# A change to a kernel

A Trainium2 kernel in raw Bass. Each change is traced through the code before it is run; then its result is given, and at the end why.

## The inputs

The reference program's inputs, by name, type and shape:

~~~text
x: float32 [12500, 256]
src: int32 [200000]
dst: int32 [200000]
L0_gnn_eps: float32 [1]
L0_gnn_W1: float32 [256, 512]
L0_gnn_b1: float32 [512]
L0_gnn_W2: float32 [512, 256]
L0_gnn_b2: float32 [256]
L0_gnn_gamma: float32 [256]
L0_gnn_beta: float32 [256]
L0_ffn_gate_w: float32 [256, 8]
L0_ffn_gate_b: float32 [8]
L0_ffn_w1: float32 [8, 256, 1024]
L0_ffn_b1: float32 [8, 1024]
L0_ffn_w2: float32 [8, 1024, 256]
L0_ffn_b2: float32 [8, 256]
~~~

## The kernel

This version passes the check below. Parts that the changes do not touch are left out, as marked.

~~~python
import itertools
import math
from contextlib import ExitStack
from dataclasses import dataclass
import numpy as np
import concourse.bass as bass
from concourse import mybir
ALU = mybir.AluOpType
ACT = mybir.ActivationFunctionType
AX = mybir.AxisListType
RMAX = bass.bass_isa.ReduceOp.max
F32 = mybir.dt.float32
# ... lines 13 to 16 left out
D = 256
# ... lines 18 to 25 left out
QT = 4
QN = QT * P
NQ = -(-N // QN)
# ... lines 29 to 64 left out
R5 = 5
# ... lines 66 to 96 left out
def closed_before(group):
    return max([0] + [QN * (q + 1) for q, (it, r) in AT.items() if it * RG + r <= group])
# ... lines 99 to 107 left out
def walk(engine, stages, count, ring):
# ... lines 109 to 114 left out
    with engine.Fori(1, count // ring - 1) as it:
        for j in range(ring):
            for stage, lag in stages:
                stage(it * ring + j - lag, (j - lag) % ring, it if j >= lag else it - 1)
    for s in range(count - ring, count + max(lag for _, lag in stages)):
        step(s)
def wait_count(engine, sem, value, register, step=1):
    if isinstance(value, int):
        engine.wait_ge(sem, value)
    else:
        engine.wait_ge(sem, register)
        engine.reg_add(register, register, step)
def counter(engine, name, start):
    register = engine.alloc_register(name)
    engine.reg_mov(register, start)
    return register
def at(q, n=1):
    return bass.ds(q * n, n)
def kernel_program(nc, x, src, dst, src_tail, dst_tail, eps, W1, b1, W2, b2, gamma, beta, gate_w, gate_b,
                   w1, xb1, w2, xb2, out):
    table = nc.dram_tensor("table", (P, NB, 2 * D), F16, kind="Internal").ap()
# ... lines 136 to 138 left out
    with ExitStack() as whole:
# ... lines 140 to 148 left out
        with ExitStack() as gnn:
            def hold(name, shape, dt):
                return gnn.enter_context(nc.sbuf_tensor(name, shape, dt))
            nodes = hold("nodes", [P, NQ, QT * D], F32)
# ... lines 153 to 155 left out
            with ExitStack() as edges:
# ... lines 157 to 159 left out
                plan = Plan(
                    cold=lend("cold", [P, NG * GT], F32), key=lend("key", [P, HT], F32), low=lend("low", [P, HT], F32),
# ... lines 162 to 172 left out
                with ExitStack() as signals:
                    norm = stage_norm(nc, signals, x, src, dst, src_tail, dst_tail, eps, b1, b2, gamma, beta, table,
                                      rows_of, targets, ident, epsc, nodes, plan, halves, w1f, w2f, W1s, W2s, b1s, b2s,
                                      gam, bet)
                    halves.taken = NG + HG
                    fixed = stage_edges(nc, norm, halves, table, rows_of, targets, buf, ident, nodes, plan, stats, w1f, w2f, W1, W2, W1s,
                                W2s, b1s, b2s)
            signals = whole.enter_context(ExitStack())
            route = stage_route(nc, signals, x, gate_w, gate_b, buf, out, ident, epsc, nodes, stats, gam, bet, w1, xb1, w2,
# ... lines 182 to 201 left out
        assert self.taken <= 4 * DK * F
        names = "abcd"[:len(shape)]
        return part.bitcast(dt).rearrange(f"p ({' '.join(names)}) -> p {' '.join(names)}",
                                          **dict(zip(names, shape)))
@dataclass
class Plan:
    cold: object
    key: object
    low: object
    words: object
    cols: object
    unit: object
    least: object
    above: object
    below: object
    upper: object
    lower: object
    general: object
    base: object
    iota: object
    ring: object
    selfs: object
    counts: object
@dataclass
class Norm:
    sync: object
    gpsimd: object
    scalar: object
    vector: object
    s_tab: object
    s_kept: object
    s_lo: object
    s_self: object
    s_plan: object
    s_id: object
def flat32(tensor):
    return tensor[:, :, :].rearrange("p a b -> p (a b)")
def stage_norm(nc, signals, x, src, dst, src_tail, dst_tail, eps, b1, b2, gamma, beta, table, rows_of, targets,
               ident, epsc, nodes, plan, halves, w1f, w2f, W1s, W2s, b1s, b2s, gam, bet):
    with ExitStack() as ctx:
        def sb(name, shape, dt):
            return ctx.enter_context(nc.sbuf_tensor(name, shape, dt))
        def sem(name):
            return signals.enter_context(nc.semaphore(name))
        xin = flat32(plan.counts).bitcast(F32)[:, 0:R5 * QT * D].rearrange("p (r t d) -> p r t d", r=R5, t=QT)
        src_all = flat32(w1f).bitcast(I32)[:, 0:EP]
        dsti = flat32(w2f).bitcast(I32)[:, 0:EP]
        ranges_of = flat32(w1f).bitcast(I32)[:, EP:EP + NP]
        pair = halves.lend(F16, R5, QT, 2 * D)
        st = halves.lend(F32, R5, QT, 6)
        mv = halves.lend(F32, R5, QT, 2)
        sd = halves.lend(F32, R5, QT)
        off = halves.lend(F32, R5, QT)
        rsl = halves.lend(F32, R5, QT)
        row_no = halves.lend(I32, EP)
        epsl = sb("n_epsl", [P, 1], F32)
        epsb = sb("n_epsb", [P, 1], F32)
        ends = sb("n_ends", [P, 2 * NP + 2 * HT], F32)
        most = sb("n_most", [P, 2 * NP + 2 * HT], F32)
        rest = flat32(plan.counts).bitcast(F32)[:, R5 * QT * D:]
        kone = rest[:, 0:HT]
        block = rest[:, HT:HT + 2 * NP].bitcast(I32).rearrange("p (a n) -> p a n", a=2)
        block8 = rest[:, HT + 2 * NP:HT + 2 * NP + 2 * NG].rearrange("p (a n) -> p a n", a=2)
        hot_min = flat32(W2s)[:, 0:HT]
        bound = flat32(W2s)[:, HT:HT + NG]
        gmin = flat32(W1s)[:, 0:HG]
        gmini = flat32(W1s).bitcast(I32)[:, HG:2 * HG]
        spans = flat32(W1s)[:, 2 * HG:2 * HG + NG]
        spani = flat32(W1s).bitcast(I32)[:, 2 * HG + NG:2 * HG + 2 * NG]
        blocki = flat32(W2s).bitcast(I32)[:, HT + NG:HT + 3 * NG].rearrange("p (a g) -> p a g", a=2)
        high = block[:, 0, 0:HT]
        WRONGS = (HT - 1, HG, HT - 16, NG, NU, 1, SINGLE)
        wrong = [ends[:, sum(WRONGS[:i]):sum(WRONGS[:i + 1])] for i in range(len(WRONGS))]
        worst = sb("n_worst", [P, 1], F32)
        ok = sb("n_ok", [P, 1], F32)
        okm1 = sb("n_okm1", [P, 1], F32)
        place = sb("n_place", [P, 1], F32)
        first = sb("n_first", [P, NU], F32)
        turnf = sb("n_turnf", [P, NU], I32)
        s_x = [sem(f"n_x{j}") for j in range(R5)]
        s_tab = [sem(f"n_tab{j}") for j in range(R5)]
# ... lines 283 to 297 stand in the diff
                else:
                    sp.dma_start(xin[:, j, :, :],
# ... lines 300 to 316 stand in the diff
                    load(it * R5 + j, j, it)
            sp.wait_ge(s_dst, 32)
            sp.dma_start(targets, dsti).then_inc(s_kept, 16)
            sp.wait_ge(s_rows, 1)
            sp.dma_start(rows_of, row_no[:, :]).then_inc(s_kept, 16)
            for q in range(NQ - R5, NQ):
                store(q - R5, q % R5, q // R5 - 1)
                load(q, q % R5, q // R5)
            for q in range(NQ - R5, NQ):
                store(q, q % R5, q // R5)
            for j in range(R5):
                sp.wait_ge(s_tab[j], 16 * (NQ // R5))
            sp.wait_ge(s_kept, 32)
        def norm_gpsimd(pool):
            nc.gpsimd.memset(src_all[:, EFULL:EP], 0).then_inc(s_pad, 1)
            nc.gpsimd.memset(dsti[:, EFULL:EP], PAD_DST).then_inc(s_pad, 1)
            nc.gpsimd.memset(epsl[:, :], EPS / X_SCALE**2).then_inc(s_epsc, 1)
            nc.gpsimd.memset(epsc[:, :], EPS).then_inc(s_const, 1)
            nc.gpsimd.memset(ident[:, :], 0.0).then_inc(s_id, 1)
            for a, b, least in BOUNDS:
                nc.gpsimd.memset(bound[:, a:b], float(least)).then_inc(s_const, 1)
            nc.gpsimd.iota(place[:, :], pattern=[[0, 1]], base=0, channel_multiplier=1,
                           allow_small_or_imprecise_dtypes=True).then_inc(s_const, 1)
            nc.gpsimd.iota(plan.base[:, :], pattern=[[P, NB]], base=0, channel_multiplier=0,
                           allow_small_or_imprecise_dtypes=True).then_inc(s_const, 1)
            nc.gpsimd.iota(plan.iota[:, :], pattern=[[1, KEY]], base=0, channel_multiplier=0,
                           allow_small_or_imprecise_dtypes=True).then_inc(s_const, 1)
            for half in range(2):
                nc.gpsimd.iota(plan.ring[:, half * P:(half + 1) * P], pattern=[[1, P]], base=0,
                               channel_multiplier=0, allow_small_or_imprecise_dtypes=True).then_inc(s_const, 1)
# ... lines 347 to 354 stand in the diff
            with nc.allow_non_contiguous_dma(reason="small vectors"):
                for tile, vector in ((b1s, b1), (b2s, b2), (gam, gamma), (bet, beta)):
                    act.dma_start(tile[:, :], vector.rearrange("(c p) -> p c", p=P)).then_inc(s_w, 16)
            def std(q, j, rnd):
                act.wait_ge(s_var, q + 1)
                nc.scalar.activation(sd[:, j, :], mv[:, j, :, 1], ACT.Sqrt, scale=1.0 / X_SCALE**2,
# ... lines 361 to 373 stand in the diff
            normed = counter(act, "n_normed", R5)
            walk(act, [(std, 0), (parts, 1)], NQ, R5)
            act.wait_ge(s_w, 64)
        def norm_vector(dve):
            dve.wait_ge(s_eps, 16)
# ... lines 379 to 384 stand in the diff
                ins.then_inc(s_rng, 1)
                dve.wait_ge(s_rng, link[0])
            def also(ins):
                link[0] += 1
                ins.then_inc(s_rng, 1)
            def stat(q, j, rnd):
                if isinstance(q, int) and q == NQ - 1:
                    dve.wait_ge(s_x[j], 16 * rnd + 32)
                else:
                    dve.wait_ge(s_x[j], rnd * 16 + 16)
                for t in range(QT):
                    ins = nc.vector.bn_stats(st[:, j, t, :], xin[:, j, t, :])
                ins.then_inc(s_stat, 1)
                wait_count(dve, s_stat, q + 1, stat_seen)
                for t in range(QT):
                    ins = nc.vector.bn_aggr(mv[:, j, t, :], st[:, j, t, :])
                ins.then_inc(s_var, 1)
            def norm(q, j, rnd):
                dve.wait_ge(s_std, q + 1)
                nc.vector.reciprocal(rsl[:, j, :], sd[:, j, :]).then_inc(s_rst, 1)
# ... lines 405 to 413 stand in the diff
            def extremes():
                dve.wait_ge(s_dst, 32)
                also(nc.vector.tensor_copy(plan.cold[:, :], dsti[:, HT:EP]))
                then(nc.vector.tensor_copy(ends[:, hot_to], dsti[:, 0:HT]))
                for tiles, a, b in ((ends[:, hot_to], 0, HT // PT), (plan.cold[:, :], HT // PT, NP)):
                    by_four = tiles.rearrange("p (g t) -> p g t", t=PT)
                    also(nc.vector.tensor_reduce(ends[:, a:b], by_four, AX.X, ALU.min))
                    also(nc.vector.tensor_reduce(ends[:, NP + a:NP + b], by_four, AX.X, ALU.max))
                dve.wait_ge(s_rng, link[0])
                also(nc.vector.tensor_scalar(ends[:, 0:NP], ends[:, 0:NP], -1.0, None, ALU.mult))
                then(nc.vector.tensor_scalar(ends[:, hot_from], ends[:, hot_to], -1.0, None, ALU.mult))
                dve.sem_inc(s_ends, 1)
            def sources():
                dve.wait_ge(s_src, 32)
                then(nc.vector.tensor_scalar(row_no[:, :], src_all, 7, None, ALU.arith_shift_right))
                also(nc.vector.tensor_copy(high, row_no[:, 0:HT]))
                then(nc.vector.scalar_tensor_tensor(out=plan.low[:, :], in0=row_no[:, 0:HT], scalar=-float(P),
                                                    in1=src_all[:, 0:HT], op0=ALU.mult, op1=ALU.add))
                then(nc.vector.tensor_scalar(src_all, src_all, float(NB), None, ALU.mult))
                then(nc.vector.scalar_tensor_tensor(out=row_no[:, :], in0=row_no[:, :], scalar=1.0 - NB * P,
                                                    in1=src_all, op0=ALU.mult, op1=ALU.add))
                dve.sem_inc(s_rows, 1)
                then(nc.vector.scalar_tensor_tensor(out=kone, in0=high, scalar=float(TW), in1=ends[:, hot_to],
                                                    op0=ALU.mult, op1=ALU.add))
            def windows():
                dve.wait_ge(s_most, 1)
                dve.wait_ge(s_const, CONSTS)
                hot_max = most[:, hot_to]
                then(nc.vector.tensor_scalar(hot_min, most[:, hot_from], -1.0, None, ALU.mult))
# ... lines 443 to 445 left out
                also(nc.vector.tensor_tensor(wrong[0], hot_max[:, 0:HT - 1], hot_min[:, 1:HT], ALU.subtract))
                for t0, n, g, g0 in PHASES:
                    also(nc.vector.scalar_tensor_tensor(
                        out=wrong[1][:, g0:g0 + n // g], in0=hot_max[:, t0 + g - 1:t0 + n:g], scalar=-float(TW - 1),
                        in1=hot_min[:, t0:t0 + n:g], op0=ALU.add, op1=ALU.subtract))
                also(nc.vector.scalar_tensor_tensor(out=wrong[2], in0=hot_max[:, 0:HT - 16], scalar=1.0,
                                                    in1=hot_min[:, 16:HT], op0=ALU.add, op1=ALU.subtract))
                for u in range(NU):
                    also(nc.vector.scalar_tensor_tensor(
                        out=wrong[4][:, u:u + 1], in0=hot_max[:, FIRST[u + 1] - 1:FIRST[u + 1]],
                        scalar=-float(P - 1), in1=hot_min[:, FIRST[u]:FIRST[u] + 1], op0=ALU.add,
                        op1=ALU.subtract))
                also(nc.vector.tensor_scalar(wrong[5], hot_max[:, HT - 1:HT], float(HOT_END - 1), None, ALU.subtract))
# ... lines 459 to 464 left out
                also(nc.vector.tensor_scalar(okm1[:, :], ok[:, :], 1.0, None, ALU.subtract))
# ... lines 466 to 468 left out
            def words():
# ... lines 470 to 484 left out
                then(nc.vector.tensor_tensor(spani, block8[:, 1, :], plan.least[:, :], ALU.subtract))
# ... lines 486 to 496 left out
                then(nc.vector.tensor_scalar(spans, spans, float(IDLE), None, ALU.subtract))
                also(nc.vector.tensor_scalar(plan.words[:, :], spans, ok[:, 0:1], float(IDLE), ALU.mult, ALU.add))
                for u in range(NU):
                    also(nc.vector.tensor_scalar(first[:, u:u + 1], hot_min[:, FIRST[u]:FIRST[u] + 1],
                                                 ok[:, 0:1], None, ALU.mult))
                dve.wait_ge(s_rng, link[0])
                then(nc.vector.tensor_copy(plan.unit[:, :], first[:, :]))
                then(nc.vector.tensor_scalar(turnf[:, :], plan.unit[:, :], P - 1, None, ALU.bitwise_and))
                then(nc.vector.tensor_scalar(plan.upper[:, :], turnf[:, :], place[:, 0:1], 1.0 / X_SCALE, ALU.is_le,
                                             ALU.mult))
                also(nc.vector.tensor_scalar(plan.lower[:, :], plan.upper[:, :], -1.0, 1.0 / X_SCALE, ALU.mult,
                                             ALU.add))
            def columns():
                for t0, n, g, g0 in PHASES:
                    for i in range(g):
                        also(nc.vector.tensor_tensor(kone[:, t0 + i:t0 + n:g], kone[:, t0 + i:t0 + n:g],
                                                     gmin[:, g0:g0 + n // g], ALU.subtract))
                dve.wait_ge(s_rng, link[0])
                also(nc.vector.tensor_scalar(plan.key[:, :], kone, ok[:, 0:1], okm1[:, 0:1], ALU.mult, ALU.add))
                also(nc.vector.tensor_scalar(plan.cold[:, :], plan.cold[:, :], ok[:, 0:1], okm1[:, 0:1], ALU.mult,
                                             ALU.add))
            def ranges(q, j, rnd):
                if not isinstance(q, int):
                    return
                if q == 3:
                    extremes()
                if q == 4:
                    sources()
            walk(dve, [(stat, 0), (norm, 1), (low, 2), (ranges, 0)], NQ, R5)
            windows()
            words()
            columns()
            dve.wait_ge(s_rng, link[0])
            dve.sem_inc(s_plan, 1)
        return Norm(norm_sync, norm_gpsimd, norm_scalar, norm_vector, s_tab, s_kept, s_lo, s_self, s_plan, s_id)
def stage_edges(nc, norm, halves, table, rows_of, targets, buf, ident, nodes, plan, stats, w1f, w2f, W1, W2, W1s, W2s, b1s,
                b2s):
    with ExitStack() as ctx:
        def sb(name, shape, dt):
            return ctx.enter_context(nc.sbuf_tensor(name, shape, dt))
        def psum(name, shape, dt):
            return ctx.enter_context(nc.psum_tensor(name, shape, dt))
        def sem(name):
            return ctx.enter_context(nc.semaphore(name))
        OR = 6
        BANKS = 4
        LAST = P * -(-(N - (NQ - 1) * QN) // P)
        ZR = 2
        ZEROS = NX * SLOTS // (P * ZR)
        COUNT_ZEROS = -(-HI * CW // (2 * ZR * ROW))
        OWN = 17
        part = flat32(w1f).bitcast(F16)[:, 0:2 * XK * 2 * D].rearrange("p (r k d) -> p r k d", r=2, k=XK)
        tall = flat32(w2f).bitcast(F16)[:, 0:OR * OH].rearrange("p (r c) -> p r c", r=OR)
        ranges_of = flat32(w1f).bitcast(I32)[:, EP:EP + NP]
        counts = plan.counts
        got = halves.lend(F16, RG, GT, 2 * D)
        idx = halves.lend(I32, 2, RG * GT)
        zero = halves.lend(F32, ZR * ROW)
        ends = list(itertools.accumulate((0, NX, NB, P // 2, P // 2)))
        assert ends[-1] <= ZR * ROW
        fixed = Fixed(zero[:, ends[0]:ends[1]], zero[:, ends[1]:ends[2]], zero[:, ends[2]:ends[3]].bitcast(F16),
                      zero[:, ends[3]:ends[4]].bitcast(F16))
        hot = halves.lend(F16, 2, GT, P)
        hT = sb("e_hT", [P, DK, QN], F32)
        some_rows = flat32(hT).bitcast(F16).rearrange("p (t d) -> p t d", t=PT)
        hrow = hT[:, :, :].rearrange("p k (t d) -> p (k t) d", d=D)
        mid = sb("e_mid", [P, H1C, QN], F32)
        rel = sb("e_rel", [P, 2, GT], F32)
# ... lines 565 to 586 left out
        blocks_of = nodes[:, :, :].rearrange("p q (t d) -> p (q t) d", d=D)
        def block_no(number):
            return at(nc.s_assert_within(number, 0, NB - 1, skip_runtime_bounds_check_because="stage_norm makes it"))
        def group_no(number):
            return at(nc.s_assert_within(number, 0, NG - 1, skip_runtime_bounds_check_because="an iteration's group"))
# ... lines 592 to 612 left out
        with nc.Block() as block:
            @block.sync
            def _(sp):
                norm.sync(sp)
# ... lines 617 to 621 left out
                sp.wait_ge(norm.s_plan, 1)
                with sp.If(general_rounds(sp) > 0):
                    with sp.Fori(0, general_rounds(sp)) as g:
                        sp.wait_ge(s_pfree, g + 1)
                        sp.dma_start(some[:, 0, :], rows_of[:, at(g, PT)]).then_inc(s_pin, 16)
                        sp.dma_start(some[:, 1, :], targets[:, at(g, PT)]).then_inc(s_pin, 16)
                def clear(n):
                    sp.dma_start(buf[at(n, P * ZR), :].rearrange("(p r) d -> p (r d)", p=P), zero[:, :]).then_inc(s_zeroed, 16)
# ... lines 630 to 647 left out
            def _(pool):
                norm.gpsimd(pool)
                pool.wait_ge(norm.s_kept, 32)
# ... lines 651 to 660 left out
                pinned = counter(pool, "pinned", 32)
                pool.wait_ge(norm.s_plan, 1)
                with pool.If(general_rounds(pool) > 0):
                    with pool.Fori(0, general_rounds(pool)):
# ... lines 665 to 671 left out
                done = counter(pool, "done", 2)
                free = counter(pool, "free", 1)
                have = [counter(pool, "have_even", 32), counter(pool, "have_odd", 16)]
                with pool.Fori(0, SINGLE // RG // 2):
# ... lines 676 to 682 left out
                with pool.Fori(0, (NG // RG - SINGLE // RG - 1) // 2):
# ... lines 684 to 705 left out
            def _(pe):
                turn = counter(pe, "turn", 1)
                pe.sem_inc(s_pfree, 1)
                pe.wait_ge(s_init, 1)
                pe.wait_ge(norm.s_plan, 1)
                pe.wait_ge(norm.s_id, 2)
                with pe.If(general_rounds(pe) > 0):
                    with pe.Fori(0, general_rounds(pe)) as g:
                        first, end_ = block_range(pe, pe.value_load(ranges_of[0:1, at(g)], min_val=0, max_val=1 << 14))
                        pe.wait_ge(s_pgot, g * (16 * PT) + 16 * PT)
                        with pe.Fori(first, end_):
# ... lines 717 to 742 left out
                def gathered(n, r):
                    word = pe.value_load(plan.words[0:1, at(n * RG + r)], min_val=0, max_val=1 << 21)
# ... lines 745 to 747 left out
                    with pe.Fori(0, left):
# ... lines 749 to 799 left out
                        for j in range(H1C):
                            ins = nc.tensor.matmul(up[:, c, 0:width], W2s[:, j, c * P:(c + 1) * P], mid[:, j, 0:width],
                                                   start=(j == 0), stop=(j == H1C - 1))
                    ins.then_inc(s_down, 1)
                def quad_steps(step):
                    if step in TURN_AT:
                        turn_rows(TURN_AT[step])
                    if step in UP_AT:
                        product_up(UP_AT[step])
                    if step in DOWN_AT:
                        product_down(DOWN_AT[step])
                pe.reg_mov(turn, SINGLE + 1)
                pe.wait_ge(s_w, 32)
                for n in range(NIT):
                    for r in range(RG):
                        for t in tiles_at(n, r):
                            count(t)
                        if n * RG + r < SINGLE:
                            gathered_once(n * RG + r)
                        elif n * RG + r < NG:
                            gathered(n, r)
                        for number in pieces_at(n, r):
                            piece(number)
                        quad_steps(n * RG + r)
                for step in LATE:
                    quad_steps(step)
                turn_rows(NQ - 1)
                product_up(NQ - 1, LAST)
                product_down(NQ - 1, LAST)
            @block.scalar
            def _(act):
                norm.scalar(act)
                act.wait_ge(norm.s_lo, NQ)
                act.wait_ge(norm.s_self, 1)
                for q in range(OWN):
                    nc.scalar.activation(nodes[:, q, :], nodes[:, q, :], ACT.Identity,
                                         scale=plan.selfs[:, 0:1]).then_inc(s_own, 1)
                def blank(u):
                    if u == 0:
                        act.wait_ge(s_zero, 1)
                    else:
                        act.wait_ge(s_used, u * (MIX * RG * PIECES + 1) + 2)
                    all_counts = counts[:, :, :].rearrange("p k c -> p (k c)").bitcast(F32)
                    for i in range(COUNT_ZEROS):
                        a, b = i * ZR * ROW, min((i + 1) * ZR * ROW, HI * CW // 2)
                        nc.scalar.activation(all_counts[:, a:b], zero[:, 0:b - a], ACT.Identity).then_inc(s_blank, 1)
                def columns(q, width=QN):
                    k = ORDER.index(q)
                    act.wait_ge(s_turn, k + 1)
                    nc.scalar.activation(hT[:, :, 0:width], up[:, :, 0:width], ACT.Identity).then_inc(s_hT, 1)
                def hidden(q, width=QN):
                    k = ORDER.index(q)
                    for c in range(H1C):
                        act.wait_ge(s_up, k * H1C + (c + 1))
                        nc.scalar.activation(mid[:, c, 0:width], up[:, c % 2, 0:width], ACT.Relu,
                                             bias=b1s[:, c:c + 1]).then_inc(s_mid, 1)
                def results(q, width=QN):
                    k = ORDER.index(q)
                    act.wait_ge(s_down, k + 1)
                    for c in range(DK):
                        nc.scalar.activation(nodes[:, q, c * QN:c * QN + width], up[:, c, 0:width], ACT.Identity,
                                             bias=b2s[:, c:c + 1]).then_inc(s_h2, 1)
                def quad_steps(step):
                    if step in TURN_AT:
                        columns(TURN_AT[step])
                    if step in UP_AT:
                        hidden(UP_AT[step])
                    if step in DOWN_AT:
                        results(DOWN_AT[step])
                act.wait_ge(norm.s_plan, 1)
                act.dma_start(W1s[:, :, :], W1.rearrange("(k p) f -> p k f", p=P)).then_inc(s_w, 16)
                act.dma_start(W2s[:, :, :], W2.rearrange("(k p) f -> p k f", p=P)).then_inc(s_w, 16)
                blank(0)
                for n in range(NIT):
                    if n in SPREAD and SPREAD[n] + 1 < NU:
                        blank(SPREAD[n] + 1)
                    for r in range(RG):
                        quad_steps(n * RG + r)
                for step in LATE:
                    quad_steps(step)
                columns(NQ - 1, LAST)
                hidden(NQ - 1, LAST)
                results(NQ - 1, LAST)
            @block.vector
            def _(dve):
                norm.vector(dve)
                turn = counter(dve, "turn", 1)
                last = counter(dve, "last", 0)
                nc.vector.memset(sums[:, :, :], 0.0).then_inc(s_init, 1)
                dve.wait_ge(s_init, 1)
                for q in range(OWN, NQ):
                    nc.vector.tensor_scalar(nodes[:, q, :], nodes[:, q, :], plan.selfs[:, 0:1], None,
                                            ALU.mult).then_inc(s_own2, 1)
                dve.wait_ge(norm.s_kept, 32)
                dve.wait_ge(s_own, OWN)
                dve.wait_ge(s_own2, NQ - OWN)
                def one_hot(rows, number, place, tiles, s_made):
                    nc.vector.tensor_scalar(rel[:, place, 0:tiles], rows, plan.base[:, block_no(number)], None,
                                            ALU.subtract).then_inc(s_made, 1)
                    dve.wait_ge(s_made, turn)
                    for t in range(tiles):
                        ins = nc.vector.tensor_scalar(hot[:, place, t, :], plan.iota[:, 0:P], rel[:, place, t:t + 1], None,
                                                      ALU.is_equal)
                    return ins
                def add_sums(place, number):
                    row = blocks_of[:, block_no(number), :].rearrange("p a d -> p (a d)")
                    return nc.vector.scalar_tensor_tensor(out=row, in0=sums[:, place, 0:D], scalar=1.0 / X_SCALE,
                                                          in1=row, op0=ALU.mult, op1=ALU.add)
                dve.sem_inc(s_padd, 1)
                with dve.If(general_rounds(dve) > 0):
                    with dve.Fori(0, general_rounds(dve)) as g:
                        first, end_ = block_range(dve, dve.value_load(ranges_of[0:1, at(g)], min_val=0, max_val=1 << 14))
                        dve.wait_ge(s_pin, g * 32 + 32)
                        nc.vector.tensor_copy(somef[:, :], some[:, 1, :]).then_inc(s_flush, 1)
                        dve.wait_ge(s_flush, g + 1)
                        with dve.Fori(first, end_) as number:
                            one_hot(somef[:, :], dve.snap(number), 0, PT, s_prel).then_inc(s_phot, 1)
                            dve.wait_ge(s_psum, turn)
                            dve.wait_ge(s_padd, turn)
                            add_sums(0, dve.snap(number)).then_inc(s_padd, 1)
                            dve.reg_add(turn, turn, 1)
                    dve.wait_ge(s_padd, turn)
# ... lines 922 to 927 left out
                last_group = counter(dve, "last_group", SINGLE - 1)
# ... lines 929 to 936 left out
                def gathered_once(number):
                    place = (number + 1) % 2
                    nc.vector.tensor_scalar(rel[:, place, :], plan.cold[:, number * GT:(number + 1) * GT],
                                            plan.least[:, at(number)], None, ALU.subtract).then_inc(s_rel, 1)
                    word = dve.value_load(plan.words[0:1, at(number)], min_val=0, max_val=1 << 21)
# ... lines 942 to 949 left out
                    add_window(1 - place, at(max(number - 1, 0))).then_inc(s_add, 1)
                    dve.reg_mov(last, dve.snap(word % P))
                def gathered(n, r):
                    word = dve.value_load(plan.words[0:1, at(n * RG + r)], min_val=0, max_val=1 << 21)
# ... lines 954 to 956 left out
                    with dve.Fori(0, windows) as window:
                        place = dve.snap(dve.snap(turn) % 2)
                        nc.vector.tensor_scalar(rel[:, place, :], plan.cold[:, at(n * RG + r, GT)],
                                                plan.least[:, at(n * RG + r)], plan.base[:, block_no(dve.snap(window))],
                                                ALU.subtract, ALU.subtract).then_inc(s_rel, 1)
# ... lines 962 to 976 left out
                def one_hots(t):
# ... lines 978 to 980 left out
                    nc.vector.tensor_scalar(tall[:, t % OR, KEY:OH], plan.iota[:, 0:P], plan.low[:, t:t + 1], None,
# ... lines 982 to 1017 left out
                def measure(q, width=QN):
                    dve.wait_ge(s_h2, ORDER.index(q) * DK + DK)
                    for c in range(DK):
                        nc.vector.bn_stats(stats[:, c, q * 6:q * 6 + 6], nodes[:, q, c * QN:c * QN + width])
                def rows(q, turns):
# ... lines 1023 to 1026 left out
                    nc.vector.tensor_scalar(hrow.rearrange("p t d -> p (t d)"), nodes[:, q, :], 1.0, None,
                                            ALU.mult).then_inc(s_hrow, 1)
                for n in range(NIT):
                    if n in MIXED and MIXED[n][1] == 0:
                        fold(MIXED[n][0])
                    for r in range(RG):
# ... lines 1033 to 1043 left out
                        if step in TURN_AT:
                            rows(TURN_AT[step], step + 2 if n * RG < SINGLE else turn)
# ... lines 1046 to 1048 left out
                for step in LATE:
                    if step in TURN_AT:
                        rows(TURN_AT[step], turn)
                rows(NQ - 1, turn)
# ... lines 1053 to 1069 left out
def load_expert(sp, nc, w1, xb1, w2, w1f, w2f, b1f, e, signal):
    sp.dma_start(w1f[:, :, :], w1[at(e), :, :].rearrange("a (k p) f -> p (a k) f", p=P)).then_inc(signal, 16)
    sp.dma_start(w2f[:, :, :], w2[at(e), :, :].rearrange("a (k p) d -> p (a k) d", p=P)).then_inc(signal, 16)
    with nc.allow_non_contiguous_dma(reason="small vector"):
        sp.dma_start(b1f[:, :], xb1[at(e), :].rearrange("a (c p) -> p (a c)", p=P)).then_inc(signal, 16)
def stage_route(nc, signals, x, gate_w, gate_b, buf, out, ident, epsc, nodes, stats, gam, bet, w1, xb1, w2, w1f, w2f,
                b1f, halves, fixed):
    with ExitStack() as ctx:
# ... lines 1078 to 1081 left out
        def sem(name):
            return signals.enter_context(nc.semaphore(name))
# ... lines 1084 to 1092 left out
        xin = sb("r_xin", [P, R5, QT, D], F32)
# ... lines 1094 to 1131 left out
        def route_sync(sp):
# ... lines 1133 to 1135 left out
            def load(q, j, rnd):
                if not (isinstance(rnd, int) and rnd == 0):
                    sp.wait_ge(s_x2, q - R5 + 1)
                if isinstance(q, int) and q == NQ - 1:
                    sp.dma_start(xin[:, j, 0, :], x[q * QN:q * QN + P, :]).then_inc(s_x[j], 16)
                    sp.dma_start(xin[0:N - q * QN - P, j, 1, :], x[q * QN + P:N, :]).then_inc(s_x[j], 16)
                else:
                    sp.dma_start(xin[:, j, :, :],
                                 x[at(q, QN), :].rearrange("(t p) d -> p t d", p=P)).then_inc(s_x[j], 16)
            def store(q, j, rnd):
# ... lines 1146 to 1149 left out
                else:
                    sp.dma_start(out[at(q, QN), :].rearrange("(t p) d -> p t d", p=P),
                                 row[:, j, :, 0:D]).then_inc(s_out[j], 16)
            walk(sp, [(load, 0), (store, 3)], NQ, R5)
# ... lines 1154 to 1220 left out
        def route_scalar(act):
# ... lines 1222 to 1224 left out
            def norm(q, j, rnd):
                if not (isinstance(q, int) and q == 0):
                    act.wait_ge(s_turn, q)
                for k in range(DK):
                    ins = nc.scalar.activation(
                        hbn[:, k, :], nodes[:, at(q), k * QN:(k + 1) * QN].rearrange("p a b -> p (a b)"),
                        ACT.Identity, bias=shift[:, k:k + 1], scale=scale[:, k:k + 1])
                ins.then_inc(s_hbn, 1)
            def rows(q, j, rnd):
# ... lines 1234 to 1243 left out
            def columns(q, j, rnd):
# ... lines 1245 to 1248 left out
                nc.scalar.activation(row[:, j, :, D + 2], node1[:, at(q, QT)], ACT.Identity).then_inc(s_col, 1)
            walk(act, [(columns, 3), (rows, 2), (norm, 0), (std, 1)], NQ, R5)
# ... lines 1251 to 1253 left out
        def route_vector(dve):
# ... lines 1255 to 1264 left out
            nc.vector.tensor_tensor(shift[:, :], bet[:, :], ms[:, :], ALU.subtract).then_inc(s_bn, 1)
# ... lines 1266 to 1274 left out
            stat_seen = counter(dve, "r_stat_seen", R5)
            def add(q, j, rnd):
# ... lines 1277 to 1284 left out
                nc.vector.tensor_tensor(row[:, j, :, 0:D], turned[:, :, :], xin[:, j, :, :],
# ... lines 1286 to 1294 left out
            def norm(q, j, rnd):
# ... lines 1296 to 1312 left out
            def route(q, j, rnd):
# ... lines 1314 to 1328 left out
                picked(q, 3, nc.vector.tensor_tensor(row[:, j, :, D + 4:ROW], lg[:, :, :],
                                                     mx[:, :].unsqueeze(2).broadcast_to((P, QT, NX)), ALU.subtract))
# ... lines 1331 to 1350 left out
                if before:
                    placed(p, 5)
                    nc.vector.tensor_tensor(slots[:, i, :], slot2[:, :], offset[:, at(p, QT)],
# ... lines 1354 to 1357 left out
            def last_slots(p, i):
# ... lines 1359 to 1370 left out
                nc.vector.tensor_tensor(slots[:, i, :], slot2[:, :], offset[:, at(p, QT)],
                                        ALU.add).then_inc(s_slot, 1)
            walk(dve, [(add, 1), (route, 3), (norm, 1)], NQ, R5)
# ... lines 1374 to 1386 left out
            nc.vector.scalar_tensor_tensor(out=halves.w1l[:, 0, :, :], in0=w1f[:, :, :], scalar=W_SCALE,
                                           in1=halves.w1h[:, 0, :, :], op0=ALU.mult, op1=ALU.subtract)
            nc.vector.scalar_tensor_tensor(out=halves.w2l[:, 0, :, :], in0=w2f[:, :, :], scalar=W_SCALE,
                                           in1=halves.w2h[:, 0, :, :], op0=ALU.mult, op1=ALU.subtract).then_inc(s_split, 1)
        return Route(route_sync, route_gpsimd, route_tensor, route_scalar, route_vector, s_out, s_scat, s_whi, s_split,
                     s_tiles)
def stage_experts(nc, route, buf, w1, xb1, w2, xb2, out, ident, w1f, w2f, b1f, halves):
    with ExitStack() as ctx:
# ... lines 1395 to 1398 left out
        def sem(name):
            return ctx.enter_context(nc.semaphore(name))
# ... lines 1401 to 1438 left out
        def tile_counts(engine):
            word = engine.alloc_register("round_word")
            engine.wait_ge(s_tiles, 3)
            def take(s, j, rnd):
                if j == 0:
                    engine.reg_mov(word, engine.value_load(words[0:1, at(rnd)], min_val=0, max_val=1023))
# ... lines 1445 to 1459 left out
        with nc.Block() as block:
            @block.sync
            def _(sp):
# ... lines 1463 to 1475 left out
                def bias(e, h):
                    sp.dma_start(b2s[:, h, :], xb2[at(e), :].broadcast_to((P, D))).then_inc(s_w, 16)
                def load(s, j, rnd):
                    if not (isinstance(s, int) and s < RW):
                        sp.wait_ge(s_res, s - RW + 1)
                    sp.dma_start(row[:, j, :, :],
                                 buf[at(s, QN), :].rearrange("(t p) d -> p t d", p=P)).then_inc(s_row[j], 16)
                bias(0, 0)
                walk(sp, [(load, 0), (weights, 3)], NS, R8)
            @block.gpsimd
            def _(pool):
                route.gpsimd(pool)
                ready = counter(pool, "x_ready", R8 + 1 - 3)
# ... lines 1489 to 1492 left out
                def low_hidden(s, j, rnd):
                    def work():
                        if not (isinstance(s, int) and s < 2):
                            pool.wait_ge(s_down, s - 1)
                        for c in range(FC):
                            pool.wait_ge(s_mid, s * FC + c + 1)
                            nc.gpsimd.tensor_tensor(midl[:, j % 2, c, :], midf[:, c % MB, :], midh[:, j % 2, c, :],
                                                    ALU.subtract).then_inc(s_mlo, 1)
# ... lines 1501 to 1524 left out
                sent_now = counter(pool, "x_sent_now", 16)
# ... lines 1526 to 1529 left out
            def _(pe):
# ... lines 1531 to 1563 left out
                def product_down(s, j, rnd):
                    h = j // SG
                    def work(tiles):
# ... lines 1567 to 1569 left out
                        for t in range(tiles):
                            rows = slice(t * P, (t + 1) * P)
                            passes = [(m, w, k) for k in range(FC)
                                      for m, w in ((midh, w2h), (midh, w2l), (midl, w2h))]
                            for n, (m, w, k) in enumerate(passes):
                                ins = nc.tensor.matmul(down[:, t, :], m[:, j % 2, k, rows], w[:, h, k, :],
# ... lines 1576 to 1632 left out
            def _(dve):
# ... lines 1634 to 1636 left out
                def norm(s, j, rnd):
# ... lines 1638 to 1649 left out
                def low_weights(e, h):
                    dve.wait_ge(s_whi, e + 1)
                    nc.vector.tensor_scalar(b1s[:, h, :], b1f[:, :], MID_SCALE, None, ALU.mult)
                    nc.vector.scalar_tensor_tensor(out=w1l[:, h, :, :], in0=w1f[:, :, :], scalar=W_SCALE,
                                                   in1=w1h[:, h, :, :], op0=ALU.mult, op1=ALU.subtract)
                    nc.vector.scalar_tensor_tensor(out=w2l[:, h, :, :], in0=w2f[:, :, :], scalar=W_SCALE,
                                                   in1=w2h[:, h, :, :], op0=ALU.mult, op1=ALU.subtract
                                                   ).then_inc(s_split, 1)
                def low_columns(s, j, rnd):
                    dve.wait_ge(s_xT, s + 1)
                    nc.vector.scalar_tensor_tensor(out=xTl[:, j % 2, :, :], in0=turned[:, :, :], scalar=X_SCALE,
                                                   in1=xTh[:, j % 2, :, :], op0=ALU.mult, op1=ALU.subtract
# ... lines 1662 to 1673 left out
                guard_seen = counter(dve, "x_guard_seen", (R8 - 3) * 7 + 6)
# ... lines 1675 to 1708 left out
                walk(dve, [(take, 0), (norm, 0), (meta, 0), (split, 4), (finish, 3), (low_columns, 0)], NS, R8)
# ... lines 1710 to 1725 left out
    ins, aps = {}, {}
# ... lines 1727 to 1733 left out
~~~

## The check

Each version is built for the chip and then run in the instruction-level simulator with its race detector on. The run must end, and the outputs must be finite and agree with the reference within bounds. A version can fail by a data race, a semaphore race, a deadlock, NaN or inf, wrong values, a read of memory that it has not written, or a refusal by the build. The simulator fills memory that was never written with NaN and refuses most reads of bytes that still belong to an earlier tile.

## Change 1, to the kernel above

~~~diff
--- before.py
+++ after.py
@@ -283,15 +283,19 @@
         s_pad, s_src, s_dst, s_w, s_eps = sem("n_pad"), sem("n_src"), sem("n_dst"), sem("n_w"), sem("n_eps_in")
         s_self, s_epsc, s_const, s_id = sem("n_self"), sem("n_epsc"), sem("n_const"), sem("n_id")
         s_stat, s_var, s_std, s_rst, s_xn = sem("n_stat"), sem("n_var"), sem("n_std"), sem("n_rst"), sem("n_xn")
-        s_hi, s_lo = sem("n_hi"), sem("n_lo")
+        s_hi, s_lo, s_first, s_lofirst = sem("n_hi"), sem("n_lo"), sem("n_first_s"), sem("n_lofirst")
         s_ends, s_most, s_rng, s_rows, s_kept = sem("n_ends_s"), sem("n_most_s"), sem("n_rng"), sem("n_rows"), sem("n_kept")
         s_plan = sem("n_plan")
+        LOW = 3
+        def by_vector(j):
+            return 1 + j % 2
         def quad_rows(q):
             return nodes[:, at(q), :].rearrange("p a (t d) -> p (a t) d", d=D)
         def norm_sync(sp):
             def load(q, j, rnd):
                 if not (isinstance(rnd, int) and rnd == 0):
                     sp.wait_ge(s_xn, q - R5 + 1)
+                    sp.wait_ge(s_first, q - R5 + 1)
                 if isinstance(q, int) and q == NQ - 1:
                     sp.dma_start(xin[:, j, 0, :], x[q * QN:q * QN + P, :]).then_inc(s_x[j], 16)
                     sp.dma_start(xin[0:N - q * QN - P, j, 1, :], x[q * QN + P:N, :]).then_inc(s_x[j], 16)
@@ -300,17 +304,18 @@
                                  x[at(q, QN), :].rearrange("(t p) d -> p t d", p=P)).then_inc(s_x[j], 16)
             def store(q, j, rnd):
                 sp.wait_ge(s_lo, q + 1)
+                sp.wait_ge(s_lofirst, q + 1)
                 sp.dma_start(table[:, at(q, QT), :], pair[:, j, :, :]).then_inc(s_tab[j], 16)
             sp.dma_start(epsb[:, :], eps.unsqueeze(0).broadcast_to((P, 1))).then_inc(s_eps, 16)
-            for q in range(2):
+            for q in range(3):
                 load(q, q, 0)
             sp.wait_ge(s_pad, 2)
             sp.dma_start(dsti[:, 0:EFULL], dst).then_inc(s_dst, 16)
             sp.dma_start(dsti[0:ETAIL, EFULL:EFULL + 1], dst_tail).then_inc(s_dst, 16)
+            load(3, 3, 0)
             sp.dma_start(src_all[:, 0:EFULL], src).then_inc(s_src, 16)
             sp.dma_start(src_all[0:ETAIL, EFULL:EFULL + 1], src_tail).then_inc(s_src, 16)
-            for q in range(2, R5):
-                load(q, q, 0)
+            load(4, 4, 0)
             for it in range(1, NQ // R5 - 1):
                 for j in range(R5):
                     store(it * R5 + j - R5, j, it - 1)
@@ -347,8 +352,18 @@
             pool.wait_ge(s_id, 1)
             nc.gpsimd.affine_select(out=ident[:, :], in_=ident[:, :], compare_op=ALU.not_equal, fill=1.0,
                                     base=0, pattern=[[-1, P]], channel_multiplier=1).then_inc(s_id, 1)
+            def low(q, j, rnd):
+                pool.wait_ge(s_hi, q + 1)
+                rows = quad_rows(q).rearrange("p t d -> p (t d)")[:, 0:LOW * D].rearrange("p (t d) -> p t d", d=D)
+                nc.gpsimd.tensor_tensor(pair[:, j, 0:LOW, D:2 * D], rows, pair[:, j, 0:LOW, 0:D],
+                                        ALU.subtract).then_inc(s_lofirst, 1)
+            for q in range(R5):
+                low(q, q, 0)
             pool.wait_ge(s_ends, 1)
             nc.gpsimd.partition_all_reduce(most[:, :], ends[:, :], P, RMAX).then_inc(s_most, 1)
+            with pool.Fori(1, NQ // R5) as it:
+                for j in range(R5):
+                    low(it * R5 + j, j, it)
             pool.wait_ge(s_self, 1)
             pool.wait_ge(s_id, 2)
         def norm_scalar(act):
@@ -361,13 +376,14 @@
                                      bias=epsl[:, 0:1]).then_inc(s_std, 1)
             def parts(q, j, rnd):
                 act.wait_ge(s_rst, q * 2 + 2)
-                for t in range(QT):
+                for t in range(by_vector(j), QT):
                     ins = nc.scalar.activation(nodes[:, at(q), t * D:(t + 1) * D].rearrange("p a d -> p (a d)"),
                                                xin[:, j, t, :], ACT.Identity,
                                                bias=off[:, j, t:t + 1], scale=rsl[:, j, t:t + 1])
                 ins.then_inc(s_xn, 1)
                 if not (isinstance(rnd, int) and rnd == 0):
                     act.wait_ge(s_tab[j], rnd * 16)
+                act.wait_ge(s_first, q + 1)
                 wait_count(act, s_xn, q + 1, normed)
                 nc.scalar.activation(pair[:, j, :, 0:D], quad_rows(q), ACT.Identity).then_inc(s_hi, 1)
             act.wait_ge(s_epsc, 1)
@@ -379,6 +395,7 @@
             nc.vector.tensor_scalar(plan.selfs[:, :], epsb[:, :], 1.0, 1.0 / X_SCALE, ALU.add,
                                     ALU.mult).then_inc(s_self, 1)
             stat_seen = counter(dve, "n_stat_seen", R5 + 1)
+            scaled = counter(dve, "n_scaled", 2 * R5)
             link = [0]
             def then(ins):
                 link[0] += 1
@@ -405,9 +422,16 @@
                 dve.wait_ge(s_rst, q * 2 + 1)
                 nc.vector.scalar_tensor_tensor(out=off[:, j, :], in0=mv[:, j, :, 0], scalar=-1.0,
                                                in1=rsl[:, j, :], op0=ALU.mult, op1=ALU.mult).then_inc(s_rst, 1)
+                wait_count(dve, s_rst, q * 2 + 2, scaled, 2)
+                for t in range(by_vector(j)):
+                    ins = nc.vector.tensor_scalar(nodes[:, at(q), t * D:(t + 1) * D].rearrange("p a d -> p (a d)"),
+                                                  xin[:, j, t, :], rsl[:, j, t:t + 1], off[:, j, t:t + 1],
+                                                  ALU.mult, ALU.add)
+                ins.then_inc(s_first, 1)
             def low(q, j, rnd):
                 dve.wait_ge(s_hi, q + 1)
-                nc.vector.tensor_tensor(pair[:, j, :, D:2 * D], quad_rows(q), pair[:, j, :, 0:D],
+                rows = quad_rows(q).rearrange("p t d -> p (t d)")[:, LOW * D:QT * D].rearrange("p (t d) -> p t d", d=D)
+                nc.vector.tensor_tensor(pair[:, j, LOW:QT, D:2 * D], rows, pair[:, j, LOW:QT, 0:D],
                                         ALU.subtract).then_inc(s_lo, 1)
             HOTS = 2 * NP
             hot_to, hot_from = slice(HOTS, HOTS + HT), slice(HOTS + HT, HOTS + 2 * HT)
~~~

### Trace

1. Hunks in order.
   - Semaphores: adds `s_first`, `s_lofirst`, `LOW = 3` and `by_vector(j)` (1, 2, 1, 2, 1 for j = 0..4).
   - `load`: adds a wait on `s_first` for reuse of `xin`.
   - `store`: adds a wait on `s_lofirst` before the DMA out of `pair`.
   - SP prologue: order becomes loads 0, 1, 2, dst, load 3, src, load 4.
   - GpSimd: gains `low`, which reads `nodes` columns 0:768 and `pair[:, j, 0:3, 0:D]` and writes `pair[:, j, 0:3, D:2D]`. Five calls precede `s_ends`; a Fori follows the all-reduce.
   - ACT `parts`: handles t from `by_vector(j)` to 3 and waits `s_first` before the high half.
   - DVE: adds register `scaled`; `norm` writes `nodes` for t below `by_vector(j)`; `low` shrinks to t = 3.

2. Does `scaled` start at the right value? In `walk`, the loop's first trip has it = 1, j = 0, and lag 1 for `norm`, so q = 4. The target `q * 2 + 2` is 10, and `counter(dve, "n_scaled", 2 * R5)` is 10. The next q = 5 needs 12, and the step is 2. Each q adds two to `s_rst`, from the reciprocal and the `off` instruction. At the end q is an integer again and the value is used directly. The count agrees.

3. Are the quarters of a quad all written once? For j = 0, DVE writes t = 0 and ACT 1, 2, 3. For j = 1, DVE writes 0, 1 and ACT 2, 3. Both stages have lag 1 and receive j = q % 5, in the loop too, as `(j - lag) % ring`. Neither range is empty, so `ins` is always bound. The DVE operands are fp32 SBUF tensors with `[P, 1]` fp32 scalars, which the Trainium skill's VectorE page allows.

4. Are the new scalars fresh when DVE reads them? `rsl` is covered by the wait at `q * 2 + 1`, and `off` by the new wait at `q * 2 + 2`. A wait on the producer's semaphore is what the VectorE page asks for in a same-engine read after write. Closed.

5. Can `xin` be overwritten early? Load of q = 5 waits `s_xn >= 1` and `s_first >= 1`; load of NQ-1 waits both at NQ-5. Those cover the ACT readers and the new DVE readers. The `bn_stats` reads precede both through `s_stat`, `s_var` and `s_std`. Closed.

6. Is the high half complete? ACT waits `s_first >= q + 1` and `s_xn >= q + 1`, then writes all four high rows and raises `s_hi`. GpSimd's `low` waits `s_hi >= q + 1`, which carries both writers of `nodes` and the writer of the high half. DVE's `low` waits the same. Their outputs are disjoint: rows 0..2 and row 3. `pair` reuse is guarded because `s_hi` of a later round follows `act.wait_ge(s_tab[j], rnd * 16)`. SP's store now waits both `s_lo` and `s_lofirst`. Nothing fails in this loop.

7. Is there a cycle between GpSimd and DVE? GpSimd runs low(0..4), needing `s_hi` = 5. That needs ACT parts(4), which needs DVE norm(4), at DVE step 5. DVE reaches it past `extremes` at step 3, needing only `s_dst` = 32, and `sources` at step 4, needing `s_src` = 32. SP issues dst after load 2 and src after load 3, with only `s_pad` = 2 in between, and GpSimd sets that first. `s_ends` rises at DVE step 3. During the all-reduce, stores from q = 5 stall on `s_lofirst`, but DVE waits for `s_most` only in `windows()`, after its walk. GpSimd then runs `Fori(1, NQ // R5)`, giving q = 5 to NQ-1, which fills `s_lofirst` to NQ. No cycle is found.

8. Is the subtraction legal on GpSimd? Both inputs and the output are SBUF: `nodes` fp32, `pair` fp16. No PSUM is involved. `low_hidden` has the same operation from a float source and a half. The view of `nodes` keeps the partition as dim 0 and takes 3 * 256 elements. Legal by the printed operands.

9. Who next writes the bytes that GpSimd's `low` reads? `nodes` is scaled in place in `stage_edges`. ACT does `nc.scalar.activation(nodes[:, q, :], nodes[:, q, :], ...)` for q = 0..16 after `act.wait_ge(norm.s_lo, NQ)`. DVE does `nc.vector.tensor_scalar(nodes[:, q, :], nodes[:, q, :], plan.selfs[:, 0:1], ...)` for q = 17..NQ-1. Before the change DVE itself was the reader in `low`, so its own later waits, on `s_rng` and `s_init`, stood in front of its later writes, and `s_lo` told ACT. Now `s_lo` speaks only for row t = 3.

10. Does anything make DVE wait for GpSimd's last `low`? `s_lofirst` is local to `stage_norm`, is absent from the returned `Norm`, and is waited for only in SP's `store`. DVE after its walk waits `s_most >= 1`, signalled by the all-reduce, which GpSimd issues before low(5) onward. It waits `s_const`, from the start of GpSimd's program, and its own `s_rng`. Then come `dve.sem_inc(s_plan, 1)`, the `sums` memset, `dve.wait_ge(s_init, 1)` and the scaling. `norm.s_kept`, `s_own` and `s_own2` are waited for only after the scaling writes. Some lines of `windows` and `words` are left out, but the diff leaves them unchanged, so none can name `s_lofirst`.

11. Can an indirect chain cover the last quad? For q = NQ-1, ACT waits `s_tab[4] >= 16 * (NQ/5 - 1)`, so the store of q = NQ-6 has landed, and with it GpSimd low up to NQ-6. `s_hi` and DVE's `low` inherit only that much. The final five stores wait for GpSimd low(NQ-5..NQ-1), but their completion is awaited in the printed lines by SP, at `sp.wait_ge(s_tab[j], 16 * (NQ // R5))`; nothing printed relays it to DVE before the scaling. So GpSimd low(NQ-1) reads `nodes[:, NQ-1, 0:768]` while DVE writes `nodes[:, NQ-1, :]` with no order between them. The work in `windows`, `words` and `columns` makes the overlap less likely in time but orders nothing.

12. Is the ACT side exposed as well? ACT scales up to q = 16 behind `s_lo`, with GpSimd ordered only up to NQ-6. That is covered if NQ is 22 or more. N is left out, so this one stays open; it does not affect step 11, which holds for any NQ above 17.

13. Weighing. The ring indices, counter starts, startup order and `pair` stores hold. The consumers in the next stage still take `s_lo`, or DVE's own waits, as the sign that the low halves are done, although three quarters of that reading moved to GpSimd. The reads of the last quads against the in-place scaling by DVE have no semaphore path. If GpSimd were late enough, low halves would also come out wrong, but the unordered pair is met first by the race detector. The forecast is a data race on `nodes`.

Verdict before the run: it fails with a data race (chance of passing: 6 in 100).

### Result

The version failed with a data race.

~~~text
RaceCondition: Single-core race (core 0)
WRITE(nodes) without proper synchronization with prior op READ(nodes) which is Pool instruction #66, but this WRITE is only synchronized with Pool instructions through #64.
Prior Instruction I-827 :  PL TensorTensor out=[dt.float16@halves_set+1006:[[16384, 128], [512, 3], [1, 256]]] in=[dt.float32@nodes_set:R[Pool_tmp_832][[25600, 128], [1, 768]], dt.float16@halves_set+750:[[16384, 128], [512, 3], [1, 256]]] op=AluOpType.subtract  update:S[n_lofirst]++1
Current Instruction I-10584 : DVE TensorScalarPtr out=[dt.float32@nodes_set+20480:[[25600, 128], [1, 1024]]] in=[dt.float32@nodes_set+20480:[[25600, 128], [1, 1024]], dt.float32@selfs_set:[[1, 128], [1, 1]]] op0=AluOpType.mult reverse0=False op1=AluOpType.bypass reverse1=False apply_transpose=False is_tensor_scalar_addr=False is_scalar_tensor_tensor=False is_tensor_tensor_scan=False negate_second_output=False  update:S[e_own2]++1
~~~

## Trying a fix

Step 11 found it: DVE's scaling write I-10584 starts at `nodes` offset 20480, quad 20 of 25600 / 1024 = 25; Pool's read is #66, synchronization reaches #64. DVE needs `s_lofirst` at NQ before scaling. Step 12 closes at NQ = 25, so ACT needs nothing.

~~~diff
--- before.py
+++ after.py
@@ -552,4 +552,5 @@
             columns()
             dve.wait_ge(s_rng, link[0])
+            dve.wait_ge(s_lofirst, NQ)
             dve.sem_inc(s_plan, 1)
         return Norm(norm_sync, norm_gpsimd, norm_scalar, norm_vector, s_tab, s_kept, s_lo, s_self, s_plan, s_id)
~~~

GpSimd raises `s_lofirst` five times before the all-reduce and 20 times in its loop, so the wait for 25 is met and covers every read of `nodes`. Those calls need only `s_hi` and the earlier `s_ends`, never `s_plan`, so no cycle forms. The later `s_plan` also carries the order to the other engines. What remains is a hidden fault in left-out users of `pair`'s bytes, which is less likely. Chance of passing: 87 in 100.

The patched version passed the check.

The run confirms that the wait for 25 is reached and that the check finds no other fault; the patched version was not run on a chip. It cures the fault: DVE scales only after every GpSimd `low`. Placed before `dve.sem_inc(s_plan, 1)`, it also holds the engines that wait for `s_plan`, which this race does not need. Exposing `s_lofirst` through `Norm` and waiting just before the scaling would order only DVE's writes and what follows them.

## Why change 1 failed

The deciding rule is the message's, applied to the code's semaphores: a write needs a completion path from every earlier reader of its bytes on another engine. Before the change DVE was itself the reader, so its own waits on `s_rng` and `s_init` stood in front of its scaling, and `s_lo` spoke for the whole low half to ACT.

On a chip the engines meet only through semaphores, as the Trainium skill's architecture page says. A late GpSimd would subtract from scaled values and store wrong low halves in `table`; not run.

The trace in hindsight. The forecast was right, by the real cause. Steps 9 to 11 decided it: the in-place scaling, the missing wait on `s_lofirst`, and the indirect chain ending at NQ-6.

The doubt of step 12 closes: "covered if NQ is 22 or more" is met by 25, since ACT scales only through quad 16 and GpSimd is ordered through 19. It was no second fault in the failing version, and the patched version passed with no added wait on ACT. Step 10 touched left-out lines of `windows` and `words`, soundly, as the diff leaves them unchanged. The wrong low halves of step 13 were not seen in a run.

To carry over. When part of a reading stage moves to another engine under a new semaphore, look for later writes of the same buffer, in the next stage too. Check that each write waits for the count that the last moved read of its bytes raises, or is ordered behind that read by a chain. For a write to the last quads, follow the chain to the last ring round.
